# A change to a kernel

A Trainium2 kernel in raw Bass. Each change is traced through the code before it is run; then its result is given, and at the end why.

## The inputs

From the reference program:

~~~python
kernel_name = 'mk_recurrent_d1_jaxref_r8_5d26f3'
~~~

The reference program's inputs, by name, type and shape:

~~~text
L0_attn_input_states: float32 [1, 1024, 512]
L0_attn_in_proj_w: float32 [18560, 512]
L0_attn_conv_w: float32 [10240, 1, 4]
L0_attn_conv_b: float32 [10240]
L0_attn_dt_bias: float32 [128]
L0_attn_A_log: float32 [128]
L0_attn_D: float32 [128]
L0_attn_norm_w: float32 [8192]
L0_attn_out_w: float32 [512, 8192]
L0_ffn_W_base: float32 [512, 512]
L0_ffn_b_base: float32 [512]
L0_ffn_W_router: float32 [8, 512]
L0_ffn_A: float32 [8, 16, 512]
L0_ffn_B: float32 [8, 512, 16]
~~~

## The kernel

This version passes the check below. Parts that the changes do not touch are left out, as marked.

~~~python
from contextlib import ExitStack
import concourse.bass as bass
from concourse import mybir
ALU = mybir.AluOpType
ACT = mybir.ActivationFunctionType
F32 = mybir.dt.float32
F32R = mybir.dt.float32r
U32 = mybir.dt.uint32
AX = mybir.AxisListType
P = 128
L = 1024
HID = 512
KT = HID // P
H, HP, N, G, K = 128, 64, 128, 8, 4
INTER = H * HP
CS = 128
NC = L // CS
HALF = L // 2
CH = HALF // CS
GH = H // G
NP = INTER // G // P
NT = 2 + 2 * NP
AHEAD = 3
EPS = 1e-5
E_, R_ = 8, 16
LORA_SCALE = 2.0
BELOW_ALL = -2.0 ** 126
def split_terms(hi, lo, xhi, xlo):
    return ((hi, xhi), (hi, xlo), (lo, xhi))
def prologue(nc, d, xnh, xnl):
    with ExitStack() as ctx:
        def sb(name, shape, dt=F32):
            return ctx.enter_context(nc.sbuf_tensor(name, shape, dt))
        def sem(name):
            return ctx.enter_context(nc.semaphore(name))
        ps = ctx.enter_context(nc.psum_tensor("pro_ps", [P, 8, 512], F32))
        xin = sb("xin", [P, NC, HID])
        ident = sb("p_ident", [P, P])
# ... lines 39 to 44 left out
        RA = E_ * R_ + E_
# ... lines 46 to 52 left out
        v, u, w1, lnw, d1, e0, rr = (sb(n, [P, L]) for n in ("dv", "du", "dw", "dln", "dd", "de", "dr"))
        dt, cum = sb("dt", [P, L]), sb("cum", [P, L])
        chi, clo = sb("chi", [P, L], F32R), sb("clo", [P, L], F32R)
        cdec = sb("cdecp", [P, NC])
        sT = sb("sT", [P, G, 3, NC, GH])
# ... lines 58 to 81 left out
        FX, FD, FR, FT, FH, FF = 0, 8, 10, 18, 24, 26
        def bank(f):
            return ps[:, f % 8, :]
# ... lines 85 to 89 left out
        def _(sp):
            sp.dma_start(xin[:, 0, :], d["x"][0]).then_inc(s_x[0], 16)
            sp.dma_start(wdt[:, :], d["wdt"]).then_inc(s_wd, 16)
            for m in range(1, NC):
                sp.dma_start(xin[:, m, :], d["x"][m]).then_inc(s_x[m], 16)
            sp.dma_start(hpar[:, :], d["hpar"]).then_inc(s_par, 16)
            sp.dma_start(wra[:, :], d["wra"]).then_inc(s_wr, 16)
            sp.dma_start(wb[:, :], d["wb"]).then_inc(s_wb, 16)
            sp.dma_start(bt[:, :], d["bt"]).then_inc(s_bt, 16)
            sp.dma_start(bb[:, :], d["bb"].broadcast_to([P, HID])).then_inc(s_bt, 16)
            sp.wait_ge(s_da, 4)
            sp.dma_start(d["hl"][0], chi[:, :].bitcast(F32)).then_inc(s_st, 16)
            sp.wait_ge(s_dv, 14)
            sp.dma_start(d["hl"][1], clo[:, :].bitcast(F32)).then_inc(s_st, 16)
            sp.wait_ge(s_da, 6)
            sp.dma_start(d["cdec"].rearrange("c h -> h c"), cdec[:, :], allow_slow_non_contiguous=True).then_inc(s_st, 16)
            sp.wait_ge(s_T, 6)
            sp.dma_start(d["sT"].rearrange("g p a -> p g a"),
                         sT[:, :, :, :, :].rearrange("p g a c h -> p g (a c h)")).then_inc(s_st, 16)
            for m in range(NC):
                sp.wait_ge(s_f2, m + 1)
                sp.dma_start(d["g2"][m], ff[:, m % 2, :]).then_inc(s_ffst[m % 2], 16)
            sp.wait_ge(s_st, 64)
            for i in range(2):
                sp.wait_ge(s_ffst[i], 16 * NC // 2)
        @block.gpsimd
        def _(pool):
            pool.memset(ident[:, :], 0.0).then_inc(s_const, 1)
            pool.wait_ge(s_const, 1)
            pool.affine_select(out=ident[:, :], in_=ident[:, :], compare_op=ALU.not_equal, fill=1.0, base=0,
                               pattern=[[-1, P]], channel_multiplier=1).then_inc(s_const, 1)
            pool.memset(mhalf[:, :], -0.5).then_inc(s_const, 1)
            pool.memset(reset[:, :], 1.0).then_inc(s_const, 1)
            pool.wait_ge(s_const, 4)
            pool.memset(reset[:, :].rearrange("p (c t) -> p c t", t=CS)[:, :, 0:1], 0.0).then_inc(s_const, 1)
            for e in range(E_):
                pool.memset(iot[:, e:e + 1], float(e)).then_inc(s_const, 1)
            pool.wait_ge(s_hi, 1)
            pool.tensor_tensor(wdtl[:, :], wdt[:, :], wdth[:, :], ALU.subtract).then_inc(s_lo, 1)
            pool.wait_ge(s_ve, 1)
            pool.tensor_tensor(rstd[:, :], ve[:, :], mhalf[:, :], ALU.pow).then_inc(s_rstd, 1)
            for n, (lo, raw, hi) in enumerate(((wral, wra, wrah), (wbl, wb, wbh))):
                pool.wait_ge(s_hi, n + 2)
                pool.tensor_tensor(lo[:, :], raw[:, :], hi[:, :], ALU.subtract).then_inc(s_lo, 1)
# ... lines 134 to 190 left out
        def _(act):
            def hi(n, dst, src, loaded):
                act.wait_ge(loaded, 16)
                act.copy(dst[:, :], src[:, :]).then_inc(s_hi, 1)
            hi(0, wdth, wdt, s_wd)
            for m in range(NC):
                act.wait_ge(s_fill, m + 1)
                act.copy(xnh[:, :, m * P:(m + 1) * P],
                         bank(FX + m).rearrange("p (k t) -> p k t", k=KT)).then_inc(s_xh, 1)
            hi(1, wrah, wra, s_wr)
            hi(2, wbh, wb, s_wb)
            act.wait_ge(s_par, 16)
            act.activation(eA[:, :], hpar[:, 1:2], ACT.Exp).then_inc(s_da, 1)
            act.wait_ge(s_dv, 4)
            act.activation(u[:, :], u[:, :], ACT.Exp, scale=-1.0).then_inc(s_da, 1)
            for m in range(NC):
                act.wait_ge(s_fill, FR + m + 1)
                act.wait_ge(s_ra, 2 * m + 1)
                act.copy(hs[:, m, :], bank(FR + m)[:, 0:E_ * R_]).then_inc(s_ra, 1)
                if m == 3:
                    act.wait_ge(s_dv, 5)
                    act.activation(lnw[:, :], w1[:, :], ACT.Ln).then_inc(s_da, 1)
            act.wait_ge(s_rt, 2 * NC + 1)
            act.activation(ex[:, :, :], ex[:, :, :], ACT.Exp).then_inc(s_rx, 1)
            act.wait_ge(s_dv, 13)
            act.copy(chi[:, :], cum[:, :]).then_inc(s_da, 1)
            act.wait_ge(s_dv, 17)
            act.activation(d1[:, :], d1[:, :], ACT.Exp).then_inc(s_da, 1)
            act.activation(cdec[:, :], cum[:, :].rearrange("p (c t) -> p c t", t=CS)[:, :, CS - 1], ACT.Exp)\
                .then_inc(s_da, 1)
            for f in range(2):
                act.wait_ge(s_fill, FH + f + 1)
                act.copy(hwT[:, f * HALF:(f + 1) * HALF], bank(FH + f)).then_inc(s_hw, 1)
            for m in range(NC):
                act.wait_ge(s_ff, m + 1)
                if m >= 2:
                    act.wait_ge(s_f2, m - 1)
                act.activation(th[:, m % 2, :], ff[:, m % 2, :], ACT.Tanh, scale=0.5).then_inc(s_th, 1)
        @block.vector
        def _(dve):
            chain = [0]
            def link(ins):
                chain[0] += 1
                ins.then_inc(s_dv, 1)
                dve.wait_ge(s_dv, chain[0])
# ... lines 236 to 240 left out
            dve.wait_ge(s_stat, 2 * NC)
            dve.tensor_scalar(ve[:, :], mv[:, :, 1], EPS, None, ALU.add).then_inc(s_ve, 1)
            dve.wait_ge(s_rstd, 1)
            for m in range(NC):
                dve.tensor_scalar(xin[:, m, :], xin[:, m, :], mv[:, m, 0:1], rstd[:, m:m + 1],
                                  ALU.subtract, ALU.mult).then_inc(s_xn, 1)
                if m:
                    lo_part(dve, m - 1)
# ... lines 249 to 270 left out
            def route(ins):
                nr[0] += 1
                ins.then_inc(s_rt, 1)
                dve.wait_ge(s_rt, nr[0])
            def per_token(x):
                return x.broadcast_to([P, NC, E_])
# ... lines 277 to 297 left out
            link(dve.reciprocal(rr[:, :], d1[:, :]))
            dve.tensor_tensor(lnw[:, :], lnw[:, :], u[:, :], ALU.mult).then_inc(s_stat, 1)
            dve.wait_ge(s_stat, 2 * NC + 1)
            dve.tensor_tensor(rr[:, :], rr[:, :], lnw[:, :], ALU.mult).then_inc(s_stat, 1)
            dve.wait_ge(s_stat, 2 * NC + 2)
            dve.scalar_tensor_tensor(dt[:, :], v[:, :], 0.0, rr[:, :], ALU.max, ALU.add).then_inc(s_stat, 1)
            dve.wait_ge(s_stat, 2 * NC + 3)
            link(dve.tensor_scalar(dt[:, :], dt[:, :], 0.0, None, ALU.max))
# ... lines 306 to 308 left out
            dve.wait_ge(s_da, 4)
            link(dve.tensor_tensor(clo[:, :], cum[:, :], chi[:, :], ALU.subtract))
            link(dve.tensor_tensor(cum[:, :], chi[:, :], clo[:, :], ALU.add))
            link(dve.tensor_scalar(rr[:, :], cum[:, :], -1.0, None, ALU.mult))
            cc = cum[:, :].rearrange("p (c t) -> p c t", t=CS)
            link(dve.tensor_tensor(d1[:, :].rearrange("p (c t) -> p c t", t=CS),
                                   cc[:, :, CS - 1:CS].broadcast_to([P, NC, CS]), cc, ALU.subtract))
# ... lines 316 to 322 left out
            for m in range(NC):
# ... lines 324 to 328 left out
                dve.scalar_tensor_tensor(ff[:, m % 2, :], th[:, m % 2, :], 1.0, ff[:, m % 2, :],
                                         ALU.add, ALU.mult).then_inc(s_f2, 1)
def mixer(nc, d, xnh, xnl):
    with ExitStack() as ctx:
        def sb(name, shape, dt=F32):
            return ctx.enter_context(nc.sbuf_tensor(name, shape, dt))
        per = {}
        def sem(name, per_group=0):
            s = ctx.enter_context(nc.semaphore(name))
            per[name] = per_group
            return s, name
        ps = ctx.enter_context(nc.psum_tensor("ps", [P, 8, 512], F32))
# ... lines 341 to 344 left out
        sT = sb("sTg", [P, 3, NC, GH])
        cdec = sb("cdecg", [P, NC, GH])
        cg = sb("cg", [P, L], F32R)
        one_head = sb("one_head", [P, GH], F32R)
        two_heads = sb("two_heads", [P, NP, P], F32R)
        ident = sb("ident", [P, P])
        ident_r = sb("ident_r", [P, P], F32R)
        above = sb("above", [P, P], F32R)
        ones = sb("ones", [P, 1])
        mhalf = sb("mhalf8", [P, NC])
        raw = sb("raw", [P, K - 1 + L])
# ... lines 356 to 359 left out
        xdt = sb("xdt", [P, L])
        ct = sb("ct", [P, L])
        btok = sb("btok", [P, L])
        xdl = sb("xdl", [P, L])
        prev = sb("prev", [P, NC, P])
        lm = sb("lm", [P, 4, HALF])
        sc = sb("sc", [P, L])
# ... lines 367 to 384 left out
        scores, s_out = sem("scores", 2), sem("scores_out", 2)
        b_turned, b_out = sem("b_turned", 2), sem("b_out", 2)
        x_turned, xdt_done, xdl_done = sem("x_turned", 2 * NP), sem("xdt_done", 2 * NP), sem("xdl_done", 2 * NP)
        chunk_states, state_step = sem("chunk_states", 2 * NP), sem("state_step", 13 * NP)
        spread, decay, e_done = sem("spread", 6 * NP), sem("decay", 4 * NP), sem("e_done", 2 * NP)
        m_done = sem("m_done", 4 * NP)
        y_intra, y_inter = sem("y_intra", 2 * NP), sem("y_inter", 2 * NP)
        inter_scaled, y_sum, y_done = sem("inter_scaled", 2 * NP), sem("y_sum", 2 * NP), sem("y_done", 2 * NP)
        gated, squared, sq_added = sem("gated", 2 * NP), sem("squared", 2 * NP), sem("sq_added", 2 * NP)
        var_made, var_out, rs_made = sem("var_made", 1), sem("var_out", 1), sem("rs_made", 1)
        out_made, out_added = sem("out_made", NC), sem("out_added", NC)
        const, const_dve = sem("const"), sem("const_dve")
        fin_in = [sem("fin_in0"), sem("fin_in1")]
        fin_mul, fin_add = sem("fin_mul"), sem("fin_add")
        fin_st = [sem("fin_st0"), sem("fin_st1")]
        def need(eng, event, g, k, back=0):
            s, name = event
            n = per[name]
            k -= back * n
            if isinstance(g, int):
                if g * n + k > 0:
                    eng.wait_ge(s, g * n + k)
            elif n + k > 0:
                eng.wait_ge(s, g * n + k)
        def did(ins, event):
            ins.then_inc(event[0], 1)
        def sl(h):
            return slice(h * HALF, (h + 1) * HALF)
        def bank(b):
            return ps[:, b, :]
        def chunk(c):
            return slice(c * CS, (c + 1) * CS)
        SPREAD = {(0, 0): 0, (0, 1): 1, (0, "E"): 2, (1, 0): 3, (1, 1): 4, (1, "E"): 5}
        OUT_BANKS = (2, 3, 6, 7)
        def spread_bank(p, h, a):
            return 4 + (6 * p + SPREAD[h, a]) % 2
        block = ctx.enter_context(nc.Block())
        @block.sync
        def _(sp):
            def load_w(g, n):
                need(sp, w_lo, g, n - 1)
                sp.dma_start(wraw[:, n % 2, :], d["wt"][g * NT + n]).then_inc(wraw_in[n % 2][0], 16)
            def group(g):
                need(sp, conv, g, 0)
                sp.dma_start(cpar[:, :, :], d["cpar"][g]).then_inc(cpar_in[0], 16)
                load_w(g, 3)
                load_w(g, 4)
                need(sp, y_done, g, 0)
                sp.dma_start(sT[:, :, :, :], d["sT"][g].rearrange("p (a c h) -> p a c h", a=3, c=NC))\
                    .then_inc(sc_in[0], 16)
                sp.dma_start(cdec[:, :, :], d["cdec"][:, bass.ds(g * GH, GH)].unsqueeze(0)
                             .broadcast_to([P, NC, GH])).then_inc(sc_in[0], 16)
                for s in range(2):
                    sp.dma_start(cg[s * GH:(s + 1) * GH, :].bitcast(F32), d["hl"][s, bass.ds(g * GH, GH), :])\
                        .then_inc(sc_in[0], 16)
                sp.dma_start(dn[:, :, :], d["dn"][g]).then_inc(dn_in[0], 16)
                load_w(g, 5)
                need(sp, out_made, g, 0)
                sp.dma_start(ow[:, :, :], d["owt"][g]).then_inc(ow_in[0], 16)
                for n in range(6, NT + AHEAD):
                    load_w(g, n)
            for n in range(AHEAD):
                load_w(0, n)
            group(0)
            with sp.Fori(1, G) as g:
                group(g)
            for m in range(NC):
                if m == 0:
                    need(sp, y_done, G, 0)
                    need(sp, x_turned, G, 0)
                if m >= 2:
                    sp.wait_ge(fin_add[0], m - 1)
                sp.dma_start(xc[:, 0, sl(m % 2)], d["g2"][m]).then_inc(fin_in[m % 2][0], 16)
                sp.dma_start(xc[:, 1, sl(m % 2)], d["x"][m]).then_inc(fin_in[m % 2][0], 16)
                if m >= 1:
                    sp.wait_ge(fin_add[0], m)
                    sp.dma_start(d["out"][m - 1], lm[:, (m - 1) % 2, :]).then_inc(fin_st[(m - 1) % 2][0], 16)
            sp.wait_ge(fin_add[0], NC)
            sp.dma_start(d["out"][NC - 1], lm[:, (NC - 1) % 2, :]).then_inc(fin_st[(NC - 1) % 2][0], 16)
            for i in range(2):
                sp.wait_ge(fin_st[i][0], 16 * NC // 2)
        @block.gpsimd
        def _(pool):
            above_f = xdl[:, P:2 * P]
            pool.memset(ident[:, :], 0.0).then_inc(const[0], 1)
            pool.memset(above_f[:, :], 0.0).then_inc(const[0], 1)
            pool.memset(ones[:, :], 1.0).then_inc(const[0], 1)
            pool.memset(mhalf[:, :], -0.5).then_inc(const[0], 1)
            pool.memset(raw[:, 0:K - 1], 0.0).then_inc(const[0], 1)
            pool.memset(prev[:, 0, :], 0.0).then_inc(const[0], 1)
            pool.memset(oacc[:, :, :], 0.0).then_inc(const[0], 1)
            pool.wait_ge(const[0], 7)
            pool.affine_select(out=ident[:, :], in_=ident[:, :], compare_op=ALU.not_equal, fill=1.0, base=0,
                               pattern=[[-1, P]], channel_multiplier=1).then_inc(const[0], 1)
            pool.affine_select(out=above_f[:, :], in_=above_f[:, :], compare_op=ALU.is_ge, fill=BELOW_ALL, base=0,
                               pattern=[[1, P]], channel_multiplier=-1).then_inc(const[0], 1)
            pool.wait_ge(const[0], 9)
            pick = xdl[:, 0:GH]
            pool.tensor_tensor(pick, ident[:, 0:GH], ident[:, GH:2 * GH], ALU.add).then_inc(const[0], 1)
            pool.memset(cg[:, :].bitcast(F32), 0.0).then_inc(const[0], 1)
            pool.wait_ge(const[0], 11)
            pool.tensor_copy(one_head[:, :], pick).then_inc(const[0], 1)
            pool.tensor_copy(ident_r[:, :], ident[:, :]).then_inc(const[0], 1)
            pool.tensor_copy(above[:, :], above_f).then_inc(const[0], 1)
            pool.tensor_copy(two_heads[:, :, :].rearrange("p n (a q) -> p (n a) q", a=2),
                             pick.unsqueeze(2).broadcast_to([P, GH, HP])).then_inc(const[0], 1)
            def low(g, n):
                need(pool, w_hi, g, n + 1)
                did(pool.tensor_tensor(wl[:, n % 3, :], wraw[:, n % 2, :], wh[:, n % 3, :], ALU.subtract), w_lo)
            def xdl_(g, p, h):
                need(pool, xdt_done, g, 2 * p + h + 1)
                need(pool, chunk_states, g, 2 * p + h - 1)
                for c in range(CH):
                    cc = h * CH + c
                    i = pool.tensor_tensor(
                        xdl[:, chunk(cc)].rearrange("p (a q) -> p a q", a=2),
                        xdt[:, chunk(cc)].rearrange("p (a q) -> p a q", a=2),
                        sT[:, 2, cc, 2 * p:2 * p + 2].unsqueeze(2).broadcast_to([P, 2, HP]), ALU.mult)
                did(i, xdl_done)
            def gate(g, p, h, back=0):
                need(pool, y_done, g, 2 * p + h + 1, back)
                need(pool, z_done, g, 2 * p + h + 1, back)
                if p == 0 and h == 0:
                    need(pool, out_made, g, 0)
                did(pool.tensor_tensor(gT[:, p, sl(h)], y[:, h, :], zb[:, p % 2, sl(h)], ALU.mult), gated)
            def add_sq(g, p, h, back=0):
                need(pool, squared, g, 2 * p + h + 1, back)
                if p == 0:
                    need(pool, var_made, g, 0)
                    i = pool.tensor_tensor(sqa[:, sl(h)], sqb[:, h, :], ones[:, :].broadcast_to([P, HALF]), ALU.mult)
                else:
                    need(pool, sq_added, g, 2 * p + h - 1, back)
                    i = pool.tensor_tensor(sqa[:, sl(h)], sqa[:, sl(h)], sqb[:, h, :], ALU.add)
                did(i, sq_added)
            def norm(g, back):
                need(pool, var_out, g, 1, back)
                need(pool, out_added, g, 0, back)
                did(pool.tensor_tensor(rs[:, :], varS[:, :], mhalf[:, :], ALU.pow), rs_made)
            def group(g, first):
                if first:
                    for n in range(AHEAD):
                        low(g, n)
                else:
                    gate(g, NP - 1, 1, 1)
                if not first:
                    add_sq(g, NP - 1, 0, 1)
                    add_sq(g, NP - 1, 1, 1)
                low(g, 3)
                low(g, 4)
                if not first:
                    norm(g, 1)
                low(g, 5)
                need(pool, sc_in, g, 64)
                for p in range(NP):
                    if p:
                        gate(g, p - 1, 1)
                    low(g, 6 + 2 * p) if 6 + 2 * p < NT + AHEAD else None
                    xdl_(g, p, 0)
                    if p:
                        add_sq(g, p - 1, 0)
                    xdl_(g, p, 1)
                    if p:
                        add_sq(g, p - 1, 1)
                    low(g, 7 + 2 * p) if 7 + 2 * p < NT + AHEAD else None
                    gate(g, p, 0)
            group(0, True)
            with pool.Fori(1, G) as g:
# ... lines 552 to 563 left out
        def _(pe):
            def project(g, n, h):
                need(pe, w_hi, g, n + 1)
                need(pe, w_lo, g, n + 1)
                if n == 0 or (n >= 4 and n % 2 == 0):
                    need(pe, z_done, g, n - 4 + h + 1 if n else h - 1)
                else:
                    t = {1: 0, 2: 1}.get(n, 2 + (n - 3) // 2)
                    need(pe, tap_out, g, 2 * t + h + 1)
                i = 0
                for k in range(KT):
                    for wt, xt in split_terms(wh, wl, xnh, xnl):
                        mm = pe.matmul(bank(h), wt[:, n % 3, k * P:(k + 1) * P], xt[:, k, sl(h)],
                                       start=i == 0, stop=i == 3 * KT - 1)
                        i += 1
                did(mm, projected)
            def variance(g, back):
                need(pe, sq_added, g, 2 * NP, back)
                need(pe, decay, g, 4 * NP, back)
                for m in range(NC):
                    mm = pe.matmul(bank(4)[:, m:m + 1], sqa[:, chunk(m)], ones[:, :], start=True, stop=True)
                did(mm, var_made)
            def output(g, m, back):
                if m == 0:
                    need(pe, gated, g, 2 * NP, back)
                    need(pe, ow_scaled, g, NP, back)
                if m < 4:
                    event, k = ((xdt_done, 2 * NP), (state_step, 13 * NP), (y_sum, 2 * NP), (inter_scaled, 2 * NP))[m]
                    need(pe, event, g, k, back)
                else:
                    need(pe, out_added, g, m - 3, back)
                for p in range(NP):
                    mm = pe.matmul(bank(OUT_BANKS[m % 4]), gT[:, p, chunk(m)], ow[:, p, :],
                                   start=p == 0, stop=p == NP - 1)
                did(mm, out_made)
# ... lines 599 to 611 left out
            def turn_x(g, p, h):
                need(pe, x_done, g, 3 + p)
                if (p, h) == (0, 0):
                    need(pe, s_out, g, 1)
                else:
                    need(pe, xdt_done, g, 2 * p + h)
                for c in range(CH):
                    mm = pe.transpose(bank(2)[:, chunk(c)], xc[:, p % 2, chunk(h * CH + c)], ident[:, :])
                did(mm, x_turned)
            def spread_(g, p, h, a):
                k = SPREAD[h, a]
                event, n = ((decay, 4 * p), (e_done, 2 * p), (decay, 4 * p + 1), (decay, 4 * p + 2),
                            (e_done, 2 * p + 1), (decay, 4 * p + 3))[k]
                need(pe, event, g, n)
                if p == 0 and k == 0:
                    need(pe, var_out, g, 0)
                    need(pe, sc_in, g, 64)
                sel = two_heads[:, p, :] if a == "E" else \
                    one_head[:, 2 * p + a:2 * p + a + 1].broadcast_to([P, P])
                out = bank(spread_bank(p, h, a))
                mm = pe.matmul(out, sel, cg[:, sl(h)], start=True, stop=a == "E")
                if a != "E":
                    mm = pe.matmul(out, ident_r[:, :], above[:, :].unsqueeze(1).broadcast_to([P, CH, CS]),
                                   start=False, stop=True)
                did(mm, spread)
            def states(g, p, h):
                need(pe, xdl_done, g, 2 * p + h + 1)
                if (p, h) == (0, 0):
                    need(pe, s_out, g, 2)
                    need(pe, b_out, g, 2)
                else:
                    need(pe, state_step, g, 13 * p + 7 * h)
                for c in range(CH - h):
                    cc = chunk(h * CH + c)
                    mm = pe.matmul(bank(3)[:, chunk(c)], btok[:, cc], xdl[:, cc], start=True, stop=True)
                did(mm, chunk_states)
            def intra(g, p, h):
                need(pe, m_done, g, 4 * p + 2 * h + 2)
                if (p, h) == (0, 0):
                    need(pe, b_out, g, 2)
                else:
                    need(pe, y_sum, g, 2 * p + h)
                for c in range(CH):
                    for a in range(2):
                        mm = pe.matmul(bank(6)[a * HP:(a + 1) * HP, chunk(c)],
                                       xdt[:, (h * CH + c) * CS + a * HP:(h * CH + c) * CS + (a + 1) * HP],
                                       lm[:, 2 * h + a, chunk(c)], start=True, stop=True)
                did(mm, y_intra)
            def inter(g, p, h):
                need(pe, state_step, g, 13 * p + (13 if h else 5))
                if (p, h) != (0, 0):
                    need(pe, inter_scaled, g, 2 * p + h)
                for c in range(CH):
                    cc = h * CH + c
                    mm = pe.matmul(bank(7)[:, chunk(c)], prev[:, cc, :], ct[:, chunk(cc)], start=True, stop=True)
                did(mm, y_inter)
            def group(g, first):
                for n in range(2):
                    project(g, n, 0)
                    project(g, n, 1)
                if not first:
                    variance(g, 1)
                    for m in range(4):
                        output(g, m, 1)
                project(g, 2, 0)
                project(g, 2, 1)
                if not first:
                    for m in range(4, NC):
                        output(g, m, 1)
                project(g, 3, 0)
                project(g, 3, 1)
                score(g, 0)
                score(g, 1)
                turn_b(g, 0)
                turn_b(g, 1)
                for p in range(NP):
                    more = p + 1 < NP
                    turn_x(g, p, 0)
                    spread_(g, p, 0, 0)
                    spread_(g, p, 0, 1)
                    if more:
                        project(g, 4 + 2 * p, 0)
                    turn_x(g, p, 1)
                    states(g, p, 0)
                    if more:
                        project(g, 4 + 2 * p, 1)
                    states(g, p, 1)
                    spread_(g, p, 0, "E")
                    spread_(g, p, 1, 0)
                    intra(g, p, 0)
                    if more:
                        project(g, 5 + 2 * p, 0)
                    inter(g, p, 0)
                    spread_(g, p, 1, 1)
                    if more:
                        project(g, 5 + 2 * p, 1)
                    spread_(g, p, 1, "E")
                    intra(g, p, 1)
                    inter(g, p, 1)
            pe.wait_ge(const[0], 15)
            group(0, True)
            with pe.Fori(1, G) as g:
                group(g, False)
            variance(G, 1)
            for m in range(NC):
                output(G, m, 1)
        @block.scalar
        def _(act):
            def high(g, n):
                need(act, wraw_in[n % 2], g, 16 * (n // 2 + 1))
                need(act, projected, g, 2 * n - 4)
                did(act.copy(wh[:, n % 3, :], wraw[:, n % 2, :]), w_hi)
            def take(g, t, n, h):
                need(act, projected, g, 2 * n + h + 1)
                need(act, conv, g, 3 * t)
                need(act, x_done, g, t)
                did(act.copy(raw[:, K - 1 + h * HALF:K - 1 + (h + 1) * HALF], bank(h)), raw_out)
                did(act.activation(acc[:, sl(h)], bank(h), ACT.Identity, bias=cpar[:, t, K:K + 1],
                                   scale=cpar[:, t, K - 1:K]), tap_out)
            def tanh(g, t):
                need(act, conv, g, 3 * t + 3)
                did(act.activation(th[:, :], acc[:, :], ACT.Tanh), tanh_x)
            def tanh_gate(g, p, h):
                need(act, projected, g, 2 * (3 + 2 * p) + h + 1)
                need(act, gated, g, 2 * p + h - 3)
                did(act.activation(zb[:, p % 2, sl(h)], bank(h), ACT.Tanh, scale=0.5), tanh_z)
            def decays(g, p, h, a):
                need(act, spread, g, 6 * p + SPREAD[h, a] + 1)
                need(act, y_intra, g, 2 * p + h - 1)
                for c in range(CH):
                    i = act.activation(lm[:, 2 * h + a, chunk(c)], bank(spread_bank(p, h, a))[:, chunk(c)], ACT.Exp,
                                       bias=sT[:, 0, h * CH + c, 2 * p + a:2 * p + a + 1])
                did(i, decay)
            def decay_rows(g, p, h):
                need(act, spread, g, 6 * p + SPREAD[h, "E"] + 1)
                need(act, inter_scaled, g, 2 * p + h - 1)
                did(act.activation(e2[:, h, :], bank(spread_bank(p, h, "E")), ACT.Exp), e_done)
            def square(g, p, h, back=0):
                need(act, gated, g, 2 * p + h + 1, back)
                need(act, sq_added, g, 2 * p + h - 1, back)
                did(act.activation(sqb[:, h, :], gT[:, p, sl(h)], ACT.Square), squared)
# ... lines 753 to 761 left out
            def group(g, first):
                if first:
                    for n in range(AHEAD):
                        high(g, n)
                else:
                    square(g, NP - 1, 0, 1)
                    square(g, NP - 1, 1, 1)
                need(act, cpar_in, g, 16)
                did(act.mul(cpar[:, :, :], cpar[:, :, :], 0.5), cpar_half)
                need(act, cpar_half, g, 1)
                for t in range(3):
                    take(g, t, t, 0)
                    take(g, t, t, 1)
                    high(g, 3 + t)
                    tanh(g, t)
                tanh_gate(g, 0, 0)
                tanh_gate(g, 0, 1)
                b_by_token(g, 0)
                b_by_token(g, 1)
                need(act, sc_in, g, 64)
                for p in range(NP):
                    more = p + 1 < NP
                    if 6 + 2 * p < NT + AHEAD:
                        high(g, 6 + 2 * p)
                    decays(g, p, 0, 0)
                    decays(g, p, 0, 1)
                    if p:
                        square(g, p - 1, 0)
                        square(g, p - 1, 1)
                    if more:
                        take(g, 3 + p, 4 + 2 * p, 0)
                        take(g, 3 + p, 4 + 2 * p, 1)
                    if 7 + 2 * p < NT + AHEAD:
                        high(g, 7 + 2 * p)
                    decay_rows(g, p, 0)
                    decays(g, p, 1, 0)
                    scale_out(g, p)
                    if more:
                        tanh_gate(g, p + 1, 0)
                    decays(g, p, 1, 1)
                    if more:
                        tanh(g, 3 + p)
                        tanh_gate(g, p + 1, 1)
                    decay_rows(g, p, 1)
# ... lines 806 to 811 left out
        def _(dve):
            def convolve(g, t):
                need(dve, raw_out, g, 2 * t + 2)
                need(dve, tap_out, g, 2 * t + 2)
                for k in range(1, K):
                    if k > 1:
                        need(dve, conv, g, 3 * t + k - 1)
                    did(dve.scalar_tensor_tensor(acc[:, :], raw[:, K - 1 - k:K - 1 - k + L],
                                                 cpar[:, t, K - 1 - k:K - k], acc[:, :], ALU.mult, ALU.add), conv)
            def silu(g, t):
                need(dve, tanh_x, g, t + 1)
                if t == 0:
                    dst = xdt[:, :]
                    need(dve, y_intra, g, 0)
                    need(dve, xdl_done, g, 0)
                elif t == 1:
                    dst = ct[:, :]
                    need(dve, y_inter, g, 0)
                else:
                    p = t - 2
                    dst = xc[:, p % 2, :]
                    need(dve, x_turned, g, 2 * p - 2)
                    need(dve, y_done, g, 2 * p - 2)
                did(dve.scalar_tensor_tensor(dst, th[:, :], 1.0, acc[:, :], ALU.add, ALU.mult), x_done)
            def silu_gate(g, p, h):
                need(dve, tanh_z, g, 2 * p + h + 1)
                did(dve.scalar_tensor_tensor(zb[:, p % 2, sl(h)], zb[:, p % 2, sl(h)], 1.0, bank(h),
                                             ALU.add, ALU.mult), z_done)
            def take_scores(g, h):
                need(dve, scores, g, h + 1)
                did(dve.tensor_copy(sc[:, sl(h)], bank(2 + h)), s_out)
            def xdt_(g, p, h):
                need(dve, x_turned, g, 2 * p + h + 1)
                need(dve, y_intra, g, 2 * p + h - 1)
                need(dve, xdl_done, g, 2 * p + h - 1)
                if p == 0:
                    need(dve, scores, g, 2)
                    need(dve, b_turned, g, 2)
                did(dve.tensor_tensor(xdt[:, sl(h)].rearrange("p (c a q) -> p c a q", c=CH, a=2),
                                      bank(2).rearrange("p (c a q) -> p c a q", c=CH, a=2),
                                      sT[:, 1, h * CH:(h + 1) * CH, 2 * p:2 * p + 2].unsqueeze(3)
                                      .broadcast_to([P, CH, 2, HP]), ALU.mult), xdt_done)
# ... lines 854 to 871 left out
            def decayed_scores(g, p, h, a):
                need(dve, decay, g, 4 * p + 2 * h + a + 1)
                did(dve.tensor_tensor(lm[:, 2 * h + a, :], lm[:, 2 * h + a, :], sc[:, sl(h)], ALU.mult), m_done)
            def combine(g, p, h):
                need(dve, y_inter, g, 2 * p + h + 1)
                need(dve, e_done, g, 2 * p + h + 1)
                need(dve, gated, g, 2 * p + h - 1)
                did(dve.tensor_tensor(y[:, h, :], bank(7), e2[:, h, :], ALU.mult), inter_scaled)
                need(dve, inter_scaled, g, 2 * p + h + 1)
                need(dve, y_intra, g, 2 * p + h + 1)
                did(dve.tensor_tensor(y[:, h, :], bank(6), y[:, h, :], ALU.add), y_sum)
                need(dve, y_sum, g, 2 * p + h + 1)
                did(dve.scalar_tensor_tensor(y[:, h, :], xc[:, p % 2, sl(h)], dn[:, 0, p:p + 1], y[:, h, :],
                                             ALU.mult, ALU.add), y_done)
            def add_out(g, m, back):
                need(dve, out_made, g, m + 1, back)
                if m == 0:
                    need(dve, rs_made, g, 1, back)
                need(dve, out_added, g, m + 1 - NC, back)
                did(dve.scalar_tensor_tensor(oacc[:, m, :], bank(OUT_BANKS[m % 4]), rs[:, m:m + 1], oacc[:, m, :],
                                             ALU.mult, ALU.add), out_added)
            def take_var(g, back):
                need(dve, var_made, g, 1, back)
                need(dve, rs_made, g, 0, back)
                did(dve.tensor_scalar(varS[:, :], bank(4)[:, 0:NC], 1.0 / (NP * P), 4 * EPS, ALU.mult, ALU.add),
                    var_out)
            def group(g, first):
                need(dve, cpar_half, g, 1)
                convolve(g, 0)
                silu(g, 0)
                if not first:
                    take_var(g, 1)
                convolve(g, 1)
                silu(g, 1)
                if not first:
                    for m in range(4):
                        add_out(g, m, 1)
                convolve(g, 2)
                silu(g, 2)
                if not first:
                    for m in range(4, NC):
                        add_out(g, m, 1)
                silu_gate(g, 0, 0)
                silu_gate(g, 0, 1)
                take_scores(g, 0)
                take_scores(g, 1)
                need(dve, sc_in, g, 64)
                need(dve, dn_in, g, 16)
                for p in range(NP):
                    more = p + 1 < NP
                    xdt_(g, p, 0)
                    decayed_scores(g, p, 0, 0)
                    decayed_scores(g, p, 0, 1)
                    xdt_(g, p, 1)
                    carry(g, p, 0)
                    carry(g, p, 1)
                    decayed_scores(g, p, 1, 0)
                    combine(g, p, 0)
                    if more:
                        convolve(g, 3 + p)
                        silu_gate(g, p + 1, 0)
                    decayed_scores(g, p, 1, 1)
                    if more:
                        silu(g, 3 + p)
                        silu_gate(g, p + 1, 1)
                    combine(g, p, 1)
            dve.wait_ge(const[0], 15)
            group(0, True)
            with dve.Fori(1, G) as g:
                group(g, False)
            take_var(G, 1)
            for m in range(NC):
                add_out(G, m, 1)
                need(dve, out_added, G - 1, m + 1)
# ... lines 946 to 948 left out
                dve.scalar_tensor_tensor(lm[:, 2 + m % 2, :], oacc[:, m, :], 0.5, xc[:, 0, sl(m % 2)],
                                         ALU.mult, ALU.mult).then_inc(fin_mul[0], 1)
def build(nc, d):
    d["hl"] = nc.dram_tensor("cum_parts", (2, H, L), F32).ap()
    d["sT"] = nc.dram_tensor("token_scalars", (G, P, 3 * NC * GH), F32).ap()
    d["cdec"] = nc.dram_tensor("chunk_decays", (NC, H), F32).ap()
    d["g2"] = nc.dram_tensor("ffn_factor", (NC, P, HID), F32).ap()
    with ExitStack() as ctx:
        xnh = ctx.enter_context(nc.sbuf_tensor("xnT_hi", [P, KT, L], F32R))
        xnl = ctx.enter_context(nc.sbuf_tensor("xnT_lo", [P, KT, L], F32R))
        prologue(nc, d, xnh, xnl)
        mixer(nc, d, xnh, xnl)
def lay_out(a):
    import numpy as np
    def tiles(w):
        return w.reshape(-1, P, KT, P).transpose(0, 3, 2, 1)
    def arr(x):
        return np.ascontiguousarray(x)
# ... lines 967 to 984 left out
    def moving(w):
        return w.reshape(-1, KT, P).transpose(2, 1, 0).reshape(P, -1)
# ... lines 987 to 993 left out
def kernel(**inputs):
# ... lines 995 to 999 left out
    d = {k: nc.dram_tensor(k + "_in", v.shape, F32, kind="ExternalInput").ap() for k, v in arrays.items()}
    d["out"] = nc.dram_tensor("out", (NC, P, HID), F32, kind="ExternalOutput").ap()
# ... lines 1002 to 1005 left out
~~~

## The check

Each version is built for the chip and then run in the instruction-level simulator with its race detector on. The run must end, and the outputs must be finite and agree with the reference within bounds. A version can fail by a data race, a semaphore race, a deadlock, NaN or inf, wrong values, a read of memory that it has not written, or a refusal by the build. The simulator fills memory that was never written with NaN and refuses most reads of bytes that still belong to an earlier tile.

## Change 1, to the kernel above

~~~diff
--- before.py
+++ after.py
@@ -24,7 +24,6 @@
 EPS = 1e-5
 E_, R_ = 8, 16
 LORA_SCALE = 2.0
-BELOW_ALL = -2.0 ** 126
 def split_terms(hi, lo, xhi, xlo):
     return ((hi, xhi), (hi, xlo), (lo, xhi))
 def prologue(nc, d, xnh, xnl):
@@ -309,7 +308,7 @@
             dve.wait_ge(s_da, 4)
             link(dve.tensor_tensor(clo[:, :], cum[:, :], chi[:, :], ALU.subtract))
             link(dve.tensor_tensor(cum[:, :], chi[:, :], clo[:, :], ALU.add))
-            link(dve.tensor_scalar(rr[:, :], cum[:, :], -1.0, None, ALU.mult))
+            link(dve.tensor_copy(rr[:, :], cum[:, :]))
             cc = cum[:, :].rearrange("p (c t) -> p c t", t=CS)
             link(dve.tensor_tensor(d1[:, :].rearrange("p (c t) -> p c t", t=CS),
                                    cc[:, :, CS - 1:CS].broadcast_to([P, NC, CS]), cc, ALU.subtract))
@@ -348,8 +347,7 @@
         one_head = sb("one_head", [P, GH], F32R)
         two_heads = sb("two_heads", [P, NP, P], F32R)
         ident = sb("ident", [P, P])
-        ident_r = sb("ident_r", [P, P], F32R)
-        above = sb("above", [P, P], F32R)
+        tri = sb("tri", [P, P])
         ones = sb("ones", [P, 1])
         mhalf = sb("mhalf8", [P, NC])
         raw = sb("raw", [P, K - 1 + L])
@@ -386,7 +384,8 @@
         b_turned, b_out = sem("b_turned", 2), sem("b_out", 2)
         x_turned, xdt_done, xdl_done = sem("x_turned", 2 * NP), sem("xdt_done", 2 * NP), sem("xdl_done", 2 * NP)
         chunk_states, state_step = sem("chunk_states", 2 * NP), sem("state_step", 13 * NP)
-        spread, decay, e_done = sem("spread", 6 * NP), sem("decay", 4 * NP), sem("e_done", 2 * NP)
+        spread, lag = sem("spread", 6 * NP), sem("lag", 4 * NP)
+        decay, e_done = sem("decay", 4 * NP), sem("e_done", 2 * NP)
         m_done = sem("m_done", 4 * NP)
         y_intra, y_inter = sem("y_intra", 2 * NP), sem("y_inter", 2 * NP)
         inter_scaled, y_sum, y_done = sem("inter_scaled", 2 * NP), sem("y_sum", 2 * NP), sem("y_done", 2 * NP)
@@ -465,9 +464,8 @@
                 sp.wait_ge(fin_st[i][0], 16 * NC // 2)
         @block.gpsimd
         def _(pool):
-            above_f = xdl[:, P:2 * P]
             pool.memset(ident[:, :], 0.0).then_inc(const[0], 1)
-            pool.memset(above_f[:, :], 0.0).then_inc(const[0], 1)
+            pool.memset(tri[:, :], 1.0).then_inc(const[0], 1)
             pool.memset(ones[:, :], 1.0).then_inc(const[0], 1)
             pool.memset(mhalf[:, :], -0.5).then_inc(const[0], 1)
             pool.memset(raw[:, 0:K - 1], 0.0).then_inc(const[0], 1)
@@ -476,7 +474,7 @@
             pool.wait_ge(const[0], 7)
             pool.affine_select(out=ident[:, :], in_=ident[:, :], compare_op=ALU.not_equal, fill=1.0, base=0,
                                pattern=[[-1, P]], channel_multiplier=1).then_inc(const[0], 1)
-            pool.affine_select(out=above_f[:, :], in_=above_f[:, :], compare_op=ALU.is_ge, fill=BELOW_ALL, base=0,
+            pool.affine_select(out=tri[:, :], in_=tri[:, :], compare_op=ALU.is_ge, fill=0.0, base=0,
                                pattern=[[1, P]], channel_multiplier=-1).then_inc(const[0], 1)
             pool.wait_ge(const[0], 9)
             pick = xdl[:, 0:GH]
@@ -484,8 +482,6 @@
             pool.memset(cg[:, :].bitcast(F32), 0.0).then_inc(const[0], 1)
             pool.wait_ge(const[0], 11)
             pool.tensor_copy(one_head[:, :], pick).then_inc(const[0], 1)
-            pool.tensor_copy(ident_r[:, :], ident[:, :]).then_inc(const[0], 1)
-            pool.tensor_copy(above[:, :], above_f).then_inc(const[0], 1)
             pool.tensor_copy(two_heads[:, :, :].rearrange("p n (a q) -> p (n a) q", a=2),
                              pick.unsqueeze(2).broadcast_to([P, GH, HP])).then_inc(const[0], 1)
             def low(g, n):
@@ -494,13 +490,10 @@
             def xdl_(g, p, h):
                 need(pool, xdt_done, g, 2 * p + h + 1)
                 need(pool, chunk_states, g, 2 * p + h - 1)
-                for c in range(CH):
-                    cc = h * CH + c
-                    i = pool.tensor_tensor(
-                        xdl[:, chunk(cc)].rearrange("p (a q) -> p a q", a=2),
-                        xdt[:, chunk(cc)].rearrange("p (a q) -> p a q", a=2),
-                        sT[:, 2, cc, 2 * p:2 * p + 2].unsqueeze(2).broadcast_to([P, 2, HP]), ALU.mult)
-                did(i, xdl_done)
+                did(pool.tensor_tensor(xdl[:, sl(h)].rearrange("p (c a q) -> p c a q", c=CH, a=2),
+                                       xdt[:, sl(h)].rearrange("p (c a q) -> p c a q", c=CH, a=2),
+                                       sT[:, 2, h * CH:(h + 1) * CH, 2 * p:2 * p + 2].unsqueeze(3)
+                                       .broadcast_to([P, CH, 2, HP]), ALU.mult), xdl_done)
             def gate(g, p, h, back=0):
                 need(pool, y_done, g, 2 * p + h + 1, back)
                 need(pool, z_done, g, 2 * p + h + 1, back)
@@ -536,16 +529,17 @@
                 low(g, 5)
                 need(pool, sc_in, g, 64)
                 for p in range(NP):
+                    xdl_(g, p, 0)
                     if p:
                         gate(g, p - 1, 1)
-                    low(g, 6 + 2 * p) if 6 + 2 * p < NT + AHEAD else None
-                    xdl_(g, p, 0)
+                    if 6 + 2 * p < NT + AHEAD:
+                        low(g, 6 + 2 * p)
+                    xdl_(g, p, 1)
                     if p:
                         add_sq(g, p - 1, 0)
-                    xdl_(g, p, 1)
-                    if p:
                         add_sq(g, p - 1, 1)
-                    low(g, 7 + 2 * p) if 7 + 2 * p < NT + AHEAD else None
+                    if 7 + 2 * p < NT + AHEAD:
+                        low(g, 7 + 2 * p)
                     gate(g, p, 0)
             group(0, True)
             with pool.Fori(1, G) as g:
@@ -579,7 +573,7 @@
                 did(mm, projected)
             def variance(g, back):
                 need(pe, sq_added, g, 2 * NP, back)
-                need(pe, decay, g, 4 * NP, back)
+                need(pe, lag, g, 4 * NP, back)
                 for m in range(NC):
                     mm = pe.matmul(bank(4)[:, m:m + 1], sqa[:, chunk(m)], ones[:, :], start=True, stop=True)
                 did(mm, var_made)
@@ -620,8 +614,8 @@
                 did(mm, x_turned)
             def spread_(g, p, h, a):
                 k = SPREAD[h, a]
-                event, n = ((decay, 4 * p), (e_done, 2 * p), (decay, 4 * p + 1), (decay, 4 * p + 2),
-                            (e_done, 2 * p + 1), (decay, 4 * p + 3))[k]
+                event, n = ((lag, 4 * p), (e_done, 2 * p), (lag, 4 * p + 1), (lag, 4 * p + 2),
+                            (e_done, 2 * p + 1), (lag, 4 * p + 3))[k]
                 need(pe, event, g, n)
                 if p == 0 and k == 0:
                     need(pe, var_out, g, 0)
@@ -629,11 +623,7 @@
                 sel = two_heads[:, p, :] if a == "E" else \
                     one_head[:, 2 * p + a:2 * p + a + 1].broadcast_to([P, P])
                 out = bank(spread_bank(p, h, a))
-                mm = pe.matmul(out, sel, cg[:, sl(h)], start=True, stop=a == "E")
-                if a != "E":
-                    mm = pe.matmul(out, ident_r[:, :], above[:, :].unsqueeze(1).broadcast_to([P, CH, CS]),
-                                   start=False, stop=True)
-                did(mm, spread)
+                did(pe.matmul(out, sel, cg[:, sl(h)], start=True, stop=True), spread)
             def states(g, p, h):
                 need(pe, xdl_done, g, 2 * p + h + 1)
                 if (p, h) == (0, 0):
@@ -645,30 +635,34 @@
                     cc = chunk(h * CH + c)
                     mm = pe.matmul(bank(3)[:, chunk(c)], btok[:, cc], xdl[:, cc], start=True, stop=True)
                 did(mm, chunk_states)
-            def intra(g, p, h):
-                need(pe, m_done, g, 4 * p + 2 * h + 2)
+            def intra(g, p, h, back=0):
+                need(pe, m_done, g, 4 * p + 2 * h + 2, back)
                 if (p, h) == (0, 0):
                     need(pe, b_out, g, 2)
                 else:
-                    need(pe, y_sum, g, 2 * p + h)
+                    need(pe, y_sum, g, 2 * p + h, back)
                 for c in range(CH):
                     for a in range(2):
                         mm = pe.matmul(bank(6)[a * HP:(a + 1) * HP, chunk(c)],
                                        xdt[:, (h * CH + c) * CS + a * HP:(h * CH + c) * CS + (a + 1) * HP],
                                        lm[:, 2 * h + a, chunk(c)], start=True, stop=True)
                 did(mm, y_intra)
-            def inter(g, p, h):
-                need(pe, state_step, g, 13 * p + (13 if h else 5))
+            def inter(g, p, h, back=0):
+                need(pe, state_step, g, 13 * p + (13 if h else 5), back)
                 if (p, h) != (0, 0):
-                    need(pe, inter_scaled, g, 2 * p + h)
+                    need(pe, inter_scaled, g, 2 * p + h, back)
                 for c in range(CH):
                     cc = h * CH + c
                     mm = pe.matmul(bank(7)[:, chunk(c)], prev[:, cc, :], ct[:, chunk(cc)], start=True, stop=True)
                 did(mm, y_inter)
             def group(g, first):
-                for n in range(2):
-                    project(g, n, 0)
-                    project(g, n, 1)
+                project(g, 0, 0)
+                project(g, 0, 1)
+                if not first:
+                    intra(g, NP - 1, 1, 1)
+                    inter(g, NP - 1, 1, 1)
+                project(g, 1, 0)
+                project(g, 1, 1)
                 if not first:
                     variance(g, 1)
                     for m in range(4):
@@ -689,6 +683,9 @@
                     turn_x(g, p, 0)
                     spread_(g, p, 0, 0)
                     spread_(g, p, 0, 1)
+                    if p:
+                        intra(g, p - 1, 1)
+                        inter(g, p - 1, 1)
                     if more:
                         project(g, 4 + 2 * p, 0)
                     turn_x(g, p, 1)
@@ -706,12 +703,12 @@
                     if more:
                         project(g, 5 + 2 * p, 1)
                     spread_(g, p, 1, "E")
-                    intra(g, p, 1)
-                    inter(g, p, 1)
-            pe.wait_ge(const[0], 15)
+            pe.wait_ge(const[0], 13)
             group(0, True)
             with pe.Fori(1, G) as g:
                 group(g, False)
+            intra(G, NP - 1, 1, 1)
+            inter(G, NP - 1, 1, 1)
             variance(G, 1)
             for m in range(NC):
                 output(G, m, 1)
@@ -739,9 +736,11 @@
                 need(act, spread, g, 6 * p + SPREAD[h, a] + 1)
                 need(act, y_intra, g, 2 * p + h - 1)
                 for c in range(CH):
-                    i = act.activation(lm[:, 2 * h + a, chunk(c)], bank(spread_bank(p, h, a))[:, chunk(c)], ACT.Exp,
-                                       bias=sT[:, 0, h * CH + c, 2 * p + a:2 * p + a + 1])
-                did(i, decay)
+                    i = act.activation(lm[:, 2 * h + a, chunk(c)], bank(spread_bank(p, h, a))[:, chunk(c)], ACT.Relu,
+                                       bias=sT[:, 0, h * CH + c, 2 * p + a:2 * p + a + 1], scale=-1.0)
+                did(i, lag)
+                need(act, lag, g, 4 * p + 2 * h + a + 1)
+                did(act.activation(lm[:, 2 * h + a, :], lm[:, 2 * h + a, :], ACT.Exp, scale=-1.0), decay)
             def decay_rows(g, p, h):
                 need(act, spread, g, 6 * p + SPREAD[h, "E"] + 1)
                 need(act, inter_scaled, g, 2 * p + h - 1)
@@ -839,7 +838,9 @@
                                              ALU.add, ALU.mult), z_done)
             def take_scores(g, h):
                 need(dve, scores, g, h + 1)
-                did(dve.tensor_copy(sc[:, sl(h)], bank(2 + h)), s_out)
+                did(dve.tensor_tensor(sc[:, sl(h)].rearrange("p (c i) -> p c i", c=CH),
+                                      bank(2 + h).rearrange("p (c i) -> p c i", c=CH),
+                                      tri[:, :].unsqueeze(1).broadcast_to([P, CH, CS]), ALU.mult), s_out)
             def xdt_(g, p, h):
                 need(dve, x_turned, g, 2 * p + h + 1)
                 need(dve, y_intra, g, 2 * p + h - 1)
@@ -872,15 +873,15 @@
             def decayed_scores(g, p, h, a):
                 need(dve, decay, g, 4 * p + 2 * h + a + 1)
                 did(dve.tensor_tensor(lm[:, 2 * h + a, :], lm[:, 2 * h + a, :], sc[:, sl(h)], ALU.mult), m_done)
-            def combine(g, p, h):
-                need(dve, y_inter, g, 2 * p + h + 1)
-                need(dve, e_done, g, 2 * p + h + 1)
-                need(dve, gated, g, 2 * p + h - 1)
+            def combine(g, p, h, back=0):
+                need(dve, y_inter, g, 2 * p + h + 1, back)
+                need(dve, e_done, g, 2 * p + h + 1, back)
+                need(dve, gated, g, 2 * p + h - 1, back)
                 did(dve.tensor_tensor(y[:, h, :], bank(7), e2[:, h, :], ALU.mult), inter_scaled)
-                need(dve, inter_scaled, g, 2 * p + h + 1)
-                need(dve, y_intra, g, 2 * p + h + 1)
+                need(dve, inter_scaled, g, 2 * p + h + 1, back)
+                need(dve, y_intra, g, 2 * p + h + 1, back)
                 did(dve.tensor_tensor(y[:, h, :], bank(6), y[:, h, :], ALU.add), y_sum)
-                need(dve, y_sum, g, 2 * p + h + 1)
+                need(dve, y_sum, g, 2 * p + h + 1, back)
                 did(dve.scalar_tensor_tensor(y[:, h, :], xc[:, p % 2, sl(h)], dn[:, 0, p:p + 1], y[:, h, :],
                                              ALU.mult, ALU.add), y_done)
             def add_out(g, m, back):
@@ -897,6 +898,8 @@
                     var_out)
             def group(g, first):
                 need(dve, cpar_half, g, 1)
+                if not first:
+                    combine(g, NP - 1, 1, 1)
                 convolve(g, 0)
                 silu(g, 0)
                 if not first:
@@ -920,6 +923,8 @@
                 for p in range(NP):
                     more = p + 1 < NP
                     xdt_(g, p, 0)
+                    if p:
+                        combine(g, p - 1, 1)
                     decayed_scores(g, p, 0, 0)
                     decayed_scores(g, p, 0, 1)
                     xdt_(g, p, 1)
@@ -934,11 +939,11 @@
                     if more:
                         silu(g, 3 + p)
                         silu_gate(g, p + 1, 1)
-                    combine(g, p, 1)
-            dve.wait_ge(const[0], 15)
+            dve.wait_ge(const[0], 13)
             group(0, True)
             with dve.Fori(1, G) as g:
                 group(g, False)
+            combine(G, NP - 1, 1, 1)
             take_var(G, 1)
             for m in range(NC):
                 add_out(G, m, 1)
~~~

### Trace

1. Hunks in order.
 - `BELOW_ALL` goes.
 - `rr` becomes a copy of `cum`, not its negative.
 - `ident_r` and `above` go; `tri` [P, P] F32 arrives.
 - Semaphore `lag`, 4*NP per group, arrives.
 - Pool constants: `tri` is memset to 1.0 and masked to 0.0; two copies go.
 - `xdl_` becomes one instruction over [P, 4, 2, 64].
 - Pool loop: `xdl_` moves ahead of `gate`, and both `add_sq` calls follow `xdl_(g, p, 1)`.
 - `variance` and `spread_` wait on `lag`; the mask matmul goes.
 - `intra`, `inter` and `combine` gain `back`. Their h=1 calls move into the next p, or into the next group for p = NP-1.
 - The constant wait is 13 on TensorE and VectorE.
 - `decays` is Relu, then Exp in place.
 - `take_scores` multiplies by `tri`.

2. Constants: is 13 the right count? Seven memsets, two `affine_select`, then `pick` and the `cg` memset make 11. `one_head` and `two_heads` make 13. All Pool waits (7, 9, 11) still match. `tri` is written by its memset, then by the select after `pool.wait_ge(const[0], 7)`. VectorE reads it only after `dve.wait_ge(const[0], 13)`. This closes.

3. Is the arithmetic still right? The mask was additive before Exp; it is now a factor in `sc`. The bias row was -cum(s) with +cum(t) from the spread. It is now +cum(s) with `scale=-1.0`, so Relu gets cum(s) - cum(t), and Exp with scale -1 gives exp(cum(t) - cum(s)) for t at or after s, where a decaying cum makes the lag non-negative. Elsewhere Relu gives 0, Exp gives 1, and `tri` gives 0. The lines from `rr` into `sT` are left out (316 to 322), so only the sign change is followed. The values are finite.

4. `decays` in place: the Exp reads what four Relu instructions wrote. The semaphore is on the last of them, and `need(act, lag, g, 4 * p + 2 * h + a + 1)` precedes the Exp. The Trainium skill's PSUM page calls the ScalarE queue strict FIFO, so the fourth increment covers the earlier three. Operands are fp32 in SBUF and PSUM, which ScalarE reads.

5. Spread banks with the new event, at p = 1. k=0 goes to bank 4 after lag 4, the (0; 1,1) reader. k=1 goes to bank 5 after `e_done` 2. k=2 goes to bank 4 after lag 5; k=3 to bank 5 after lag 6; k=4 to bank 4 after `e_done` 3; k=5 to bank 5 after lag 7. In each case the last reader of the bank is the one named. `lag` rises before the Exp, but the Exp no longer reads PSUM. No conflict.

6. Does the delayed `intra(g, p - 1, 1)` lose its inputs? It reads `xdt` half 1 and `lm[2]`, `lm[3]`. At p = 1 it gives `y_intra` 2. `xdt_(g, 1, 1)` waits for `y_intra` 2p + h - 1 = 2, and `decays(g, 1, 1, a)` waits for 2 as well. `xdt_(g, 1, 0)` waits for 1 and touches half 0 only. Closed by those waits.

7. Does the delayed `inter(g, p - 1, 1)` lose `prev`? `carry` is partly left out, so its own waits are unseen. On TensorE `states(g, p, 0)` still follows `inter(g, p - 1, 1)`, and the Trainium skill's TensorE page says matmuls complete in program order. A carry that consumes `chunk_states` 2p + 1 is thereby behind it.

8. `xc` slots: `silu(g, 3 + p)` writes the slot of p - 1 in iteration p, waiting for `y_done` 2p. The `combine(g, p - 1, 1)` that raises it stands earlier in VectorE's same iteration. No cycle here.

9. Circular waits inside one group, at p = 1. ScalarE's `square(g, 0, 1)` waits for gated 2, so for Pool's `gate(g, 0, 1)`. That stands after `xdl_(g, 1, 0)` and waits for `y_done` 2. VectorE reaches `combine(g, 0, 1)` right after `xdt_(g, 1, 0)`, which needs `x_turned` 3. TensorE issues `turn_x(g, 1, 0)`, two spreads, `intra(g, 0, 1)` and `inter(g, 0, 1)` without needing anything ScalarE does after that square. The chain moves. Pool's `xdl_(g, 1, 1)` needs `xdt_done` 4, which comes after decayed scores whose decays precede the squares on ScalarE. It moves too. p = 7 has no project calls and follows the same order.

10. Circular waits across the group boundary, g = 1. Group 0 ends with `combine` 15 of 16 done; the sixteenth, (NP-1, 1), is now in group 1.
 VectorE begins group 1 with
 `need(dve, cpar_half, g, 1)`
 and only then `combine(g, NP - 1, 1, 1)`. `cpar_half` is raised by ScalarE's `did(act.mul(cpar[:, :, :], cpar[:, :, :], 0.5), cpar_half)`, once per group, so VectorE waits for the second increment, value 2 (its count per group is declared in an omitted line; one increment per group is printed).
 Can ScalarE reach that `act.mul`? Its group 1 begins with `square(g, NP - 1, 0, 1)` and `square(g, NP - 1, 1, 1)`, both ahead of it. The second waits for `gated` at 2*7 + 1 + 1 - 16 = 0 past 16, that is 16.
 The sixteenth `gated` is Pool's `gate(g, NP - 1, 1, 1)`, first in Pool's group 1. It starts with `need(pool, y_done, g, 2 * p + h + 1, back)`, so it waits for `y_done` 16.
 The sixteenth `y_done` is raised only at the end of `combine(g, NP - 1, 1, 1)`, behind VectorE's wait for `cpar_half`.
 So ScalarE waits for Pool, Pool for VectorE, VectorE for ScalarE.

11. Can anything break that ring? Each engine's stream is in order, and there is one printed producer per event: `gate` for `gated`, `combine` for `y_done`, the `act.mul` for `cpar_half`. Group 0 adds no spare increment: its `act.mul` gives one, its combines give 15 `y_done`, its gates give 15 `gated`. In the old code `combine(g, p, 1)` at p = 7 closed group 0 before the `cpar_half` wait, so no ring existed. No timing matters.

12. Remaining places. After the loop, `combine(G, NP - 1, 1, 1)` has no `cpar_half` in front, and TensorE's tail puts `intra` and `inter` before `variance`. SP's `need(sp, y_done, g, 0)` also hangs behind the ring. The new `xdl_` is one SBUF-only Pool instruction; it uses the same four-dim form as VectorE's `xdt_`. `take_scores` has one PSUM input and one SBUF input, which VectorE allows.

13. Weighing: the constants, arithmetic, spread banks and operand reuse close through group 0. The ring of step 10 is met at the start of group 1 on every schedule, with nothing printed that fails earlier. The forecast is that three engines stop for ever there: a deadlock.

Verdict before the run: it deadlocks (chance of passing: 3 in 100).

### Result

The version deadlocked.

~~~text
DeadlockException: Deadlock detected!
simulate(): machine quiescent with 29 timeline(s) still parked — deadlock:
  core 0 I-1292: parked on SemWait { wait: SyncWait { sync_type: semaphore, id: 172, ant_name: Some("y_done"), wait_mode: sem_ge_reg, wait_value: None, wait_reg: Some("Pool_tmp_1289") }, receive_overhead_ns: 8 }
  core 0 I-2742: parked on SemWait { wait: SyncWait { sync_type: semaphore, id: 148, ant_name: Some("tap_out"), wait_mode: sem_ge_reg, wait_value: None, wait_reg: Some("PE_tmp_2739") }, receive_overhead_ns: 29 }
  core 0 I-4828: parked on SemWait { wait: SyncWait { sync_type: semaphore, id: 173, ant_name: Some("gated"), wait_mode: sem_ge_reg, wait_value: None, wait_reg: Some("Activation_tmp_4817") }, receive_overhead_ns: 4 }
  core 0 I-6367: parked on SemWait { wait: SyncWait { sync_type: semaphore, id: 137, ant_name: Some("cpar_half"), wait_mode: sem_ge_reg, wait_value: None, wait_reg: Some("DVE_tmp_6363") }, receive_overhead_ns: 11 }
  c
~~~

## Trying a fix

Step 10 found this ring. I-1292 is Pool parked on `y_done`, I-4828 ScalarE on `gated`, I-6367 VectorE on `cpar_half`. I-2742, TensorE on `tap_out`, hangs behind it. The delayed `combine` must precede VectorE's `cpar_half` wait, which only `convolve` needs. The message is cut.

~~~diff
--- before.py
+++ after.py
@@ -898,7 +898,7 @@
                     var_out)
             def group(g, first):
-                need(dve, cpar_half, g, 1)
                 if not first:
                     combine(g, NP - 1, 1, 1)
+                need(dve, cpar_half, g, 1)
                 convolve(g, 0)
                 silu(g, 0)
~~~

The sixteenth `combine` now needs only TensorE's delayed `intra` and `inter`. The two `project(g, 0, h)` calls before them wait for weights and `z_done` values that group 0 supplies. `y_done` 16 then frees Pool's gate, ScalarE's squares and `cpar_half`. No count changes. The risk is a race or value error hidden behind the first boundary, perhaps in the left-out lines of `carry` or `scale_out`; the printed waits on reused buffers hold, so a pass is likely. Chance of passing: 88 in 100.

The patched version passed the check.

The run confirms that the new order ends, with values in bounds and no race reported; it was not run on a chip. The patch cures the fault and keeps the whole change. ScalarE's halving of `cpar` still stands behind squares that wait for the deferred combine. "must precede" is too strong: by the code, the squares behind `act.mul` would also open the ring, untested. "needs only" is false: `combine` also waits for `e_done` 16 and `gated` 14, which group 0 supplies.

## Why change 1 failed

The deciding rule comes from the code: each engine's stream stops at an unmet wait, and each event of the ring has one printed producer, so a wait placed ahead of an event's producer must not depend through other engines on the increment that this producer has still to make, or on a later one. Before the change, `combine(g, p, 1)` at p = 7 closed the old group and protected these lines. A chip would stop too; the Trainium skill's page on hangs names an unsatisfiable set of semaphore waits as a cause.

The trace in hindsight. The forecast was right. Step 10 decided it, and step 11 ruled out a spare increment.

Step 3 (the sign of the `sT` row) and step 7 (`carry`) rested partly on left-out lines, as did the per-group count of `cpar_half` in step 10. The first message confirms the ring, but that run stopped before an output. The patched version passed, so the arithmetic and the reuse of `prev` hold under this check as well.

To carry over. When the last piece of a loop body is deferred into the next trip, list every wait placed before it on its new engine position, and follow each one's producer back through the other engines to see whether it needs that piece.
